# Expert down-projection made directly in token-row layout, with its bias added on the TensorEngine and a shorter tile pipeline

A Trainium2 kernel in raw Bass, reviewed for correctness before it was run.

## The reference

~~~python
import numpy as np
import jax
import jax.numpy as jnp
def _softmax(x, axis=-1):
    return jax.nn.softmax(x, axis=axis)
def _gelu(x):
    return jax.nn.gelu(x, approximate=True)
def _silu(x):
    return jax.nn.silu(x)
def _sigmoid(x):
    return jax.nn.sigmoid(x)
def _layernorm(x, axis=-1, eps=1e-05):
    m = jnp.mean(x, axis=axis, keepdims=True)
    v = jnp.var(x, axis=axis, keepdims=True)
    return (x - m) / jnp.sqrt(v + eps)
def _scatter_add(tgt, idx, src, axis=0):
    return tgt.at[idx].add(src)
def _segment_sum(src, seg, n):
    return jax.ops.segment_sum(src, seg, n)
kernel_name = 'mk_metaformer_d2_conv_nchw512_r4_cc1b7e'
def setup_inputs(seed: int=0):
    np.random.seed(seed)
    _w = jnp.asarray
    def _rec_inputs():
        import jax
        import jax.numpy as jnp
        _gk = jax.random.key(seed)
        x = -7.109e-05 + 0.9999 * jax.random.normal(jax.random.fold_in(_gk, 1), (2, 128, 64, 64), jnp.float32)
        return x
    x = _rec_inputs()
    def _L0_conv_setup():
        import jax, jax.numpy as jnp
        import numpy as np
        B, C, H, W = (2, 128, 64, 64)
        EPS = 1e-05
        def _dwconv(x, k):
            return jax.lax.conv_general_dilated(x, k, window_strides=(1, 1), padding='VALID', dimension_numbers=('NCHW', 'OIHW', 'NCHW'), feature_group_count=x.shape[1])
        def _bn_relu(y, gamma, beta):
            m = jnp.mean(y, axis=(0, 2, 3), keepdims=True)
            v = jnp.var(y, axis=(0, 2, 3), keepdims=True)
            yn = (y - m) * jax.lax.rsqrt(v + EPS)
            return jax.nn.relu(yn * gamma.reshape(1, -1, 1, 1) + beta.reshape(1, -1, 1, 1))
        key = jax.random.key(seed)
        ks = jax.random.split(key, 11)
        inp = {'x': jax.random.normal(ks[0], (B, C, H, W), dtype=jnp.float32), 'w1': jax.random.normal(ks[1], (C, 1, H, 1), dtype=jnp.float32) * 0.05, 'w2': jax.random.normal(ks[2], (C, 1, 1, W), dtype=jnp.float32) * 0.05, 'g1': jax.random.uniform(ks[3], (C,), dtype=jnp.float32) + 0.5, 'b1': jax.random.normal(ks[4], (C,), dtype=jnp.float32) * 0.1, 'g2': jax.random.uniform(ks[5], (C,), dtype=jnp.float32) + 0.5, 'b2': jax.random.normal(ks[6], (C,), dtype=jnp.float32) * 0.1, 'lw1': jax.random.normal(ks[7], (2 * C, C), dtype=jnp.float32) * 0.02, 'lb1': jax.random.normal(ks[8], (2 * C,), dtype=jnp.float32) * 0.02, 'lw2': jax.random.normal(ks[9], (C, 2 * C), dtype=jnp.float32) * 0.02, 'lb2': jax.random.normal(ks[10], (C,), dtype=jnp.float32) * 0.02}
        return inp
    _L0_conv_all = _L0_conv_setup()
    _L0_conv_in = {k: v for k, v in _L0_conv_all.items() if k in ('w1', 'w2', 'g1', 'b1', 'g2', 'b2', 'lw1', 'lb1', 'lw2', 'lb2')}
    del _L0_conv_all
    def _L0_ffn_setup():
        import jax, jax.numpy as jnp
        import numpy as np
        TOP_K = 2
        def _moe_forward(x, Wr, br, W1, b1, W2, b2):
            leading = x.shape[:-1]
            d = x.shape[-1]
            E = Wr.shape[0]
            xf = x.reshape(-1, d)
            N = xf.shape[0]
            logits = xf @ Wr.T + br
            routing = jax.nn.softmax(logits, axis=-1)
            sel_w, sel_idx = jax.lax.top_k(routing, TOP_K)
            sel_w = sel_w / jnp.sum(sel_w, axis=-1, keepdims=True)
            combine = jnp.zeros((N, E), dtype=xf.dtype).at[jnp.arange(N)[:, None], sel_idx].add(sel_w)
            h = jax.nn.gelu(jnp.einsum('nd,edf->enf', xf, W1) + b1[:, None, :])
            y = jnp.einsum('enf,efd->end', h, W2) + b2[:, None, :]
            out = jnp.einsum('ne,end->nd', combine, y)
            return out.reshape(*leading, d)
        key = jax.random.key(seed)
        ks = jax.random.split(key, 7)
        d_model, d_ff, E = (128, 512, 8)
        B, S = (2, 512)
        std = 0.02
        return {'x': jax.random.normal(ks[0], (B, S, d_model), dtype=jnp.float32), 'Wr': jax.random.normal(ks[1], (E, d_model), dtype=jnp.float32) * std, 'br': jnp.zeros((E,), dtype=jnp.float32), 'W1': jax.random.normal(ks[2], (E, d_model, d_ff), dtype=jnp.float32) * (1.0 / np.sqrt(d_model)), 'b1': jnp.zeros((E, d_ff), dtype=jnp.float32), 'W2': jax.random.normal(ks[3], (E, d_ff, d_model), dtype=jnp.float32) * (1.0 / np.sqrt(d_ff)), 'b2': jnp.zeros((E, d_model), dtype=jnp.float32)}
    _L0_ffn_all = _L0_ffn_setup()
    _L0_ffn_in = {k: v for k, v in _L0_ffn_all.items() if k in ('Wr', 'br', 'W1', 'b1', 'W2', 'b2')}
    del _L0_ffn_all
    def _L1_conv_setup():
        import jax, jax.numpy as jnp
        import numpy as np
        KERNELS = (1, 3, 5, 7, 9, 11, 13)
        def _maxpool_same(x, k):
            if k == 1:
                return x
            return jax.lax.reduce_window(x, -jnp.inf, jax.lax.max, window_dimensions=(1, 1, k, k), window_strides=(1, 1, 1, 1), padding='SAME')
        key = jax.random.key(seed)
        k_x, k_w1, k_b1, k_w2, k_b2 = jax.random.split(key, 5)
        b, c, h, w = (8, 128, 16, 16)
        c16 = c // 16
        x = jax.random.normal(k_x, (b, c, h, w), dtype=jnp.float32)
        w1 = jax.random.normal(k_w1, (c16, c), dtype=jnp.float32) * (1.0 / np.sqrt(c))
        b1 = jax.random.normal(k_b1, (c16,), dtype=jnp.float32) * 0.1
        w2 = jax.random.normal(k_w2, (c, c16), dtype=jnp.float32) * (1.0 / np.sqrt(c16))
        b2 = jax.random.uniform(k_b2, (c,), dtype=jnp.float32, minval=0.0, maxval=6.0)
        return {'x': x, 'w1': w1, 'b1': b1, 'w2': w2, 'b2': b2}
    _L1_conv_all = _L1_conv_setup()
    _L1_conv_in = {k: v for k, v in _L1_conv_all.items() if k in ('w1', 'b1', 'w2', 'b2')}
    del _L1_conv_all
    def _L1_ffn_setup():
        import jax, jax.numpy as jnp
        import numpy as np
        TOP_K = 2
        key = jax.random.key(seed)
        ks = jax.random.split(key, 4)
        B, S, D, H, E = (2, 1024, 128, 512, 8)
        scale_in = 1.0 / np.sqrt(D)
        scale_h = 1.0 / np.sqrt(H)
        return {'x': jax.random.normal(ks[0], (B, S, D), dtype=jnp.float32), 'gate_w': jax.random.normal(ks[1], (D, E), dtype=jnp.float32) * scale_in, 'gate_b': jnp.zeros((E,), dtype=jnp.float32), 'w1': jax.random.normal(ks[2], (E, D, H), dtype=jnp.float32) * scale_in, 'b1': jnp.zeros((E, H), dtype=jnp.float32), 'w2': jax.random.normal(ks[3], (E, H, D), dtype=jnp.float32) * scale_h, 'b2': jnp.zeros((E, D), dtype=jnp.float32)}
    _L1_ffn_all = _L1_ffn_setup()
    _L1_ffn_in = {k: v for k, v in _L1_ffn_all.items() if k in ('gate_w', 'gate_b', 'w1', 'b1', 'w2', 'b2')}
    del _L1_ffn_all
    return {'x': x, 'L0_conv_w1': _L0_conv_in['w1'], 'L0_conv_w2': _L0_conv_in['w2'], 'L0_conv_g1': _L0_conv_in['g1'], 'L0_conv_b1': _L0_conv_in['b1'], 'L0_conv_g2': _L0_conv_in['g2'], 'L0_conv_b2': _L0_conv_in['b2'], 'L0_conv_lw1': _L0_conv_in['lw1'], 'L0_conv_lb1': _L0_conv_in['lb1'], 'L0_conv_lw2': _L0_conv_in['lw2'], 'L0_conv_lb2': _L0_conv_in['lb2'], 'L0_ffn_Wr': _L0_ffn_in['Wr'], 'L0_ffn_br': _L0_ffn_in['br'], 'L0_ffn_W1': _L0_ffn_in['W1'], 'L0_ffn_b1': _L0_ffn_in['b1'], 'L0_ffn_W2': _L0_ffn_in['W2'], 'L0_ffn_b2': _L0_ffn_in['b2'], 'L1_conv_w1': _L1_conv_in['w1'], 'L1_conv_b1': _L1_conv_in['b1'], 'L1_conv_w2': _L1_conv_in['w2'], 'L1_conv_b2': _L1_conv_in['b2'], 'L1_ffn_gate_w': _L1_ffn_in['gate_w'], 'L1_ffn_gate_b': _L1_ffn_in['gate_b'], 'L1_ffn_w1': _L1_ffn_in['w1'], 'L1_ffn_b1': _L1_ffn_in['b1'], 'L1_ffn_w2': _L1_ffn_in['w2'], 'L1_ffn_b2': _L1_ffn_in['b2']}
def reference(x, L0_conv_w1, L0_conv_w2, L0_conv_g1, L0_conv_b1, L0_conv_g2, L0_conv_b2, L0_conv_lw1, L0_conv_lb1, L0_conv_lw2, L0_conv_lb2, L0_ffn_Wr, L0_ffn_br, L0_ffn_W1, L0_ffn_b1, L0_ffn_W2, L0_ffn_b2, L1_conv_w1, L1_conv_b1, L1_conv_w2, L1_conv_b2, L1_ffn_gate_w, L1_ffn_gate_b, L1_ffn_w1, L1_ffn_b1, L1_ffn_w2, L1_ffn_b2):
    import jax
    import jax.numpy as jnp
    def _L0_conv_ref(x, w1, w2, g1, b1, g2, b2, lw1, lb1, lw2, lb2):
        import jax, jax.numpy as jnp
        import numpy as np
        B, C, H, W = (2, 128, 64, 64)
        EPS = 1e-05
        def _dwconv(x, k):
            return jax.lax.conv_general_dilated(x, k, window_strides=(1, 1), padding='VALID', dimension_numbers=('NCHW', 'OIHW', 'NCHW'), feature_group_count=x.shape[1])
        def _bn_relu(y, gamma, beta):
            m = jnp.mean(y, axis=(0, 2, 3), keepdims=True)
            v = jnp.var(y, axis=(0, 2, 3), keepdims=True)
            yn = (y - m) * jax.lax.rsqrt(v + EPS)
            return jax.nn.relu(yn * gamma.reshape(1, -1, 1, 1) + beta.reshape(1, -1, 1, 1))
        b, c, h, w = x.shape
        xl1 = _bn_relu(_dwconv(x, w1), g1, b1)
        xl2 = _bn_relu(_dwconv(x, w2), g2, b2)
        dot_cb = jnp.einsum('bck,bck->cb', xl1[:, :, 0, :], xl2[:, :, :, 0])
        num = dot_cb.reshape(b, c)
        num = num @ lw1.T + lb1
        num = num @ lw2.T + lb2
        num = jax.nn.softmax(num, axis=1)
        return x * num[:, :, None, None]
    def _L0_ffn_ref(x, Wr, br, W1, b1, W2, b2):
        import jax, jax.numpy as jnp
        import numpy as np
        TOP_K = 2
        def _moe_forward(x, Wr, br, W1, b1, W2, b2):
            leading = x.shape[:-1]
            d = x.shape[-1]
            E = Wr.shape[0]
            xf = x.reshape(-1, d)
            N = xf.shape[0]
            logits = xf @ Wr.T + br
            routing = jax.nn.softmax(logits, axis=-1)
            sel_w, sel_idx = jax.lax.top_k(routing, TOP_K)
            sel_w = sel_w / jnp.sum(sel_w, axis=-1, keepdims=True)
            combine = jnp.zeros((N, E), dtype=xf.dtype).at[jnp.arange(N)[:, None], sel_idx].add(sel_w)
            h = jax.nn.gelu(jnp.einsum('nd,edf->enf', xf, W1) + b1[:, None, :])
            y = jnp.einsum('enf,efd->end', h, W2) + b2[:, None, :]
            out = jnp.einsum('ne,end->nd', combine, y)
            return out.reshape(*leading, d)
        return _moe_forward(x, Wr, br, W1, b1, W2, b2)
    def _L1_conv_ref(x, w1, b1, w2, b2):
        import jax, jax.numpy as jnp
        import numpy as np
        KERNELS = (1, 3, 5, 7, 9, 11, 13)
        def _maxpool_same(x, k):
            if k == 1:
                return x
            return jax.lax.reduce_window(x, -jnp.inf, jax.lax.max, window_dimensions=(1, 1, k, k), window_strides=(1, 1, 1, 1), padding='SAME')
        b, c, h, w = x.shape
        n_k = len(KERNELS)
        gap = jnp.mean(x, axis=(2, 3))
        hmid = jax.nn.relu(jnp.einsum('bc,ec->be', gap, w1) + b1)
        score = jnp.einsum('be,ce->bc', hmid, w2) + b2
        s = jax.nn.relu(score)
        q_s = jnp.clip(jnp.floor(jax.lax.stop_gradient(s)), 0, n_k - 2).astype(jnp.int32)
        q_b = q_s + 1
        pools = jnp.stack([_maxpool_same(x, k) for k in KERNELS], axis=2)
        s_out = jnp.take_along_axis(pools, q_s[:, :, None, None, None], axis=2)[:, :, 0]
        b_out = jnp.take_along_axis(pools, q_b[:, :, None, None, None], axis=2)[:, :, 0]
        frac_b = (s - q_s.astype(s.dtype))[:, :, None, None]
        frac_s = (q_b.astype(s.dtype) - s)[:, :, None, None]
        return frac_b * b_out + frac_s * s_out + x
    def _L1_ffn_ref(x, gate_w, gate_b, w1, b1, w2, b2):
        import jax, jax.numpy as jnp
        import numpy as np
        TOP_K = 2
        B, S, D = x.shape
        E = gate_w.shape[1]
        flat_x = x.reshape(-1, D)
        gate_logits = flat_x @ gate_w + gate_b
        raw_weights = jax.nn.softmax(gate_logits, axis=-1)
        top_w, top_idx = jax.lax.top_k(raw_weights, TOP_K)
        one_hot = jax.nn.one_hot(top_idx, E, dtype=flat_x.dtype)
        gate_output = (one_hot * top_w[..., None]).sum(axis=-2)
        h = jax.nn.gelu(jnp.einsum('td,edh->teh', flat_x, w1) + b1, approximate=False)
        expert_out = jnp.einsum('teh,ehd->ted', h, w2) + b2
        combined = jnp.einsum('ted,te->td', expert_out, gate_output)
        return combined.reshape(B, S, -1)
    def _gn(v, G=32, eps=1e-05):
        B_, C_, H_, W_ = v.shape
        g = v.reshape(B_, G, C_ // G, H_, W_)
        m = jnp.mean(g, axis=(2, 3, 4), keepdims=True)
        s = jnp.var(g, axis=(2, 3, 4), keepdims=True)
        return ((g - m) / jnp.sqrt(s + eps)).reshape(v.shape)
    def _ln_c(v, eps=1e-06):
        m = jnp.mean(v, axis=1, keepdims=True)
        s = jnp.var(v, axis=1, keepdims=True)
        return (v - m) / jnp.sqrt(s + eps)
    def _ln_t(v, eps=1e-05):
        m = jnp.mean(v, axis=-1, keepdims=True)
        s = jnp.var(v, axis=-1, keepdims=True)
        return (v - m) / jnp.sqrt(s + eps)
    def _to_tokens(v):
        B_, C_, H_, W_ = v.shape
        return v.reshape(B_, C_, H_ * W_).transpose(0, 2, 1)
    def _from_tokens(t, like):
        B_, C_, H_, W_ = like.shape
        return t.transpose(0, 2, 1).reshape(B_, C_, H_, W_)
    x = x + _L0_conv_ref(_ln_c(x), L0_conv_w1, L0_conv_w2, L0_conv_g1, L0_conv_b1, L0_conv_g2, L0_conv_b2, L0_conv_lw1, L0_conv_lb1, L0_conv_lw2, L0_conv_lb2)
    t = _to_tokens(x)
    t = t + _L0_ffn_ref(_ln_t(t), L0_ffn_Wr, L0_ffn_br, L0_ffn_W1, L0_ffn_b1, L0_ffn_W2, L0_ffn_b2)
    x = _from_tokens(t, x)
    x = x + _L1_conv_ref(_ln_c(x), L1_conv_w1, L1_conv_b1, L1_conv_w2, L1_conv_b2)
    t = _to_tokens(x)
    t = t + _L1_ffn_ref(_ln_t(t), L1_ffn_gate_w, L1_ffn_gate_b, L1_ffn_w1, L1_ffn_b1, L1_ffn_w2, L1_ffn_b2)
    x = _from_tokens(t, x)
    return x
_drawn_inputs = setup_inputs
def setup_inputs(seed=0):
    import zlib
    import numpy as np
    out = dict(_drawn_inputs(seed))
    spreads = {'L0_ffn_br': (0.0, 0.1),
     'L0_ffn_b1': (0.0, 0.1),
     'L0_ffn_b2': (0.0, 0.1),
     'L1_ffn_gate_b': (0.0, 0.494),
     'L1_ffn_b1': (0.0, 0.8),
     'L1_ffn_b2': (0.0, 0.555)}
    factors = {'L0_conv_w1': 9.415,
     'L0_conv_w2': 11.219,
     'L0_conv_g1': 3.623,
     'L0_conv_b1': 5.53,
     'L0_conv_g2': 3.778,
     'L0_conv_b2': 21.026,
     'L0_conv_lb1': 64.0,
     'L0_conv_lb2': 40.974,
     'L1_conv_w1': 2.799}
    for name, (base, spread) in spreads.items():
        noise = np.random.default_rng([zlib.crc32(name.encode()), seed]).standard_normal(out[name].shape)
        drawn = base * np.exp(spread * noise) if base else spread * noise
        out[name] = jnp.asarray(drawn.astype(out[name].dtype))
    for name, factor in factors.items():
        out[name] = (out[name] * factor).astype(out[name].dtype)
    return out
~~~

## The kernel before

This version passed the check below.

Parts that the change does not touch are left out, as marked.

~~~python
from contextlib import ExitStack
import numpy as np
import concourse.bass as bass
from concourse import mybir
ALU = mybir.AluOpType
ACT = mybir.ActivationFunctionType
AX = mybir.AxisListType
F32 = mybir.dt.float32
BF16 = mybir.dt.bfloat16
I32 = mybir.dt.int32
U32 = mybir.dt.uint32
P = 128
IMAGES, SIDE = 2, 64
TOKENS = SIDE * SIDE
BLOCKS = TOKENS // P
GROUP = 4
GROUPS = BLOCKS // GROUP
EXPERTS, CHOICES, HIDDEN = 8, 2, 512
CHUNKS = HIDDEN // P
PAIRS = CHOICES * TOKENS
SLOTS = 256
HALVES = SLOTS // P
TILES = (PAIRS - EXPERTS) // SLOTS + EXPERTS
EMPTY = 2 * PAIRS
RING = 4
QUARTERS = 4
KERNELS = 7
BANDS = 3
SHARED = SIDE * 3 // 4
UNITS = 4
BIAS = CHUNKS + 1
PEEL = 7
W_AHEAD = 3
G_AHEAD = 4
AHEAD = G_AHEAD + 1
RUNS = [(0, 1), (2, 3)]
WHEN = [
# ... lines 38 to 65 left out
class Tile:
    def __init__(self, unit, j, i=None):
        self.s, self.i = unit * TILES + j, i
        run = next(r for r in RUNS if unit in r)
        self.first, self.last = run[0] * TILES, (run[-1] + 1) * TILES - 1
        self.loop_unit, self.loop_at = unit, j
    def at(self, d=0):
        if self.i is not None:
            return self.loop_unit, self.i * RING + (self.loop_at + d)
        return divmod(self.s + d, TILES)
    def has(self, d=0):
        return self.i is not None or self.first <= self.s + d <= self.last
    def old(self, d):
        return self.s + d >= 0
    def done(self, d=0, per=1, part=None):
        n = (self.s + d) * per + (per if part is None else part)
        return n if self.i is None else self.i * (RING * per) + n
    def slot(self, n, d=0):
        return (self.s + d) % n
    def landed(self, d=0, each=1):
        n = ((self.s + d) // RING + 1) * 16 * each
        return n if self.i is None else self.i * (16 * each) + n
def tile_steps(eng, unit, step, between):
    def insert(j):
        if j in between:
            between[j]()
    j = 0
    while j < TILES + 2 * ends_run(unit):
        if j < TILES:
            insert(j)
        end = min([p for p in between if p > j] + [TILES - AHEAD])
        if j >= PEEL and end - j >= 2 * RING:
            times = (end - j) // RING
            with eng.Fori(0, times) as i:
                for k in range(RING):
                    step(Tile(unit, j + k, i))
            j += times * RING
        else:
            step(Tile(unit, j))
            j += 1
    insert(TILES)
def begins_run(u):
    return any(u == r[0] for r in RUNS)
def ends_run(u):
    return any(u == r[-1] for r in RUNS)
def plan(u, **work):
    found = {}
    for at, name, *args in WHEN[u]:
        if name in work:
            before = found.get(at)
            found[at] = (lambda before=before, f=work[name], args=args: (before and before(), f(*args)))
    return found
def build(nc, x, L0_conv_w1, L0_conv_w2, L0_conv_g1, L0_conv_b1, L0_conv_g2, L0_conv_b2, L0_conv_lw1, L0_conv_lb1,
          L0_conv_lw2, L0_conv_lb2, L0_ffn_Wr, L0_ffn_br, L0_ffn_W1, L0_ffn_b1, L0_ffn_W2, L0_ffn_b2, L1_conv_w1,
          L1_conv_b1, L1_conv_w2, L1_conv_b2, L1_ffn_gate_w, L1_ffn_gate_b, L1_ffn_w1, L1_ffn_b1, L1_ffn_w2,
          L1_ffn_b2, out):
    with ExitStack() as ctx:
        def sb(name, shape, dt=F32):
            return ctx.enter_context(nc.sbuf_tensor(name, shape, dt))
        def ps(name, shape, dt=F32):
            return ctx.enter_context(nc.psum_tensor(name, shape, dt))
        def sem(name):
            return ctx.enter_context(nc.semaphore(name))
        xn_rows = [nc.dram_tensor(f"xn_rows{u}", [TOKENS, P], F32).ap() for u in range(UNITS)]
        bias_rows = nc.dram_tensor("bias_rows", [2, EXPERTS, P, BIAS], F32).ap()
        y_rows = [nc.dram_tensor(f"y_rows{u}", [PAIRS, P], F32).ap() for u in range(UNITS)]
# ... lines 132 to 200 left out
        lines = shared[:, 12 * P:14 * P].rearrange("p (k b s) -> p k b s", k=2, b=IMAGES)
        hot_blocks = sb("hot_blocks", [P, TILES * HALVES * BLOCKS])
        place_b = sb("place_b", [P, 2, CHOICES, BLOCKS], BF16)
        tile_cmp = sb("tile_cmp", [P, TILES, EXPERTS])
        tile_e = sb("tile_e", [P, TILES])
        rows_f = sb("rows_f", [P, 2, TILES * HALVES])
        tile_expert = [sb(f"tile_expert{i}", [P, TILES], I32) for i in range(2)]
        tile_rows = [sb(f"tile_rows{i}", [P, TILES, 2, HALVES]) for i in range(2)]
        gap_parts = sb("gap_parts", [P, GROUPS])
        gap = sb("gap", [P, 1])
        mix_h = sb("mix_h", [EXPERTS, 1])
        mix_s = sb("mix_s", [P, 4])
        mix_hot = sb("mix_hot", [P, 3, KERNELS])
        g_slot = sb("g_slot", [P, RING, HALVES], U32)
        s_slot = sb("s_slot", [P, RING, HALVES], U32)
        b_slot = sb("b_slot", [P, RING, BIAS])
        xg = sb("xg", [P, RING, HALVES, P])
        xT = sb("xT", [P, 2, SLOTS])
        w1s = sb("w1s", [P, RING, HIDDEN])
        w2s = sb("w2s", [P, RING, CHUNKS, P])
        hT = sb("hT", [P, 2, CHUNKS, SLOTS])
        yT = sb("yT", [P, 2, SLOTS])
        yr = sb("yr", [P, RING, HALVES, P])
        def one_hots(u, k):
            lanes = shared if k == 0 else hT if u == 0 else work[1]
            blocks = hot_blocks if k == 0 else work[2]
            if lanes is hT:
                lanes = hT[:].rearrange("p a c s -> p (a c s)")
            return (lanes[:, 0:P * BLOCKS // 2].bitcast(BF16).rearrange("p (q t) -> p q t", t=BLOCKS),
                    blocks[:, 0:TILES * HALVES * BLOCKS].bitcast(BF16).rearrange("p (a q t) -> p a q t", a=2, t=BLOCKS))
        xT_ps = ps("xT_ps", [P, 512])
        h_ps = [ps(f"h_ps{i}", [P, 2, SLOTS]) for i in range(2)]
        yT_ps = ps("yT_ps", [P, 512])
        yr_ps = ps("yr_ps", [P, 4, P])
        turn_ps = ps("turn_ps", [P, 2, 512])
        acc_ps = ps("acc_ps", [P, 512])
        s_par = sem("params_loaded")
        s_x = [[sem(f"image{b}_part{q}_loaded") for q in range(2)] for b in range(IMAGES)]
        s_const = sem("constants_made")
        s_own = sem("vector_steps")
        s_bias = sem("biases_stored")
        s_bias_in = sem("biases_gathered")
        s_turned = sem("turn_bank_filled")
# ... lines 244 to 259 left out
        s_hot = sem("one_hots_ready")
        s_hot_used = sem("one_hots_used")
        s_g_idx = sem("gather_rows_set")
        s_gath = [sem(f"gathered{i}") for i in range(RING)]
        s_w = [sem(f"weights_loaded{i}") for i in range(RING)]
        s_xt_ps = sem("x_turned")
        s_xt_sb = sem("x_turned_copied")
        s_h_ps = sem("hidden_made")
        s_h_sb = sem("hidden_activated")
        s_y_ps = sem("expert_out_made")
        s_y_sb = sem("expert_out_copied")
        s_yr_ps = sem("out_rows_turned")
        s_yr_sb = sem("out_rows_copied")
        s_scat = [sem(f"scattered{i}") for i in range(RING)]
        s_begun = sem("indirect_dmas_begun")
        s_buf = sem("work_buffers_free")
        s_y_in = [[sem(f"outputs{u}_quarter{q}_loaded") for q in range(QUARTERS)] for u in range(UNITS)]
        s_shared = sem("last_outputs_times_shares")
        s_done = sem("output_stored")
        W1 = [L0_ffn_W1, L1_ffn_w1]
        W2 = [L0_ffn_W2, L1_ffn_w2]
        small = [
            (conv_w[:, 0, :], L0_conv_w1.rearrange("c a h b -> c (a h b)")),
            (conv_w[:, 1, :], L0_conv_w2.rearrange("c a b w -> c (a b w)")),
            (gamma[:, 0:1], L0_conv_g1.rearrange("(c a) -> c a", a=1)),
            (gamma[:, 1:2], L0_conv_g2.rearrange("(c a) -> c a", a=1)),
            (beta[:, 0:1], L0_conv_b1.rearrange("(c a) -> c a", a=1)),
            (beta[:, 1:2], L0_conv_b2.rearrange("(c a) -> c a", a=1)),
            (lw1[:, 0, :], L0_conv_lw1[0:P, :]),
            (lw1[:, 1, :], L0_conv_lw1[P:2 * P, :]),
            (lw2[:, :, :], L0_conv_lw2.rearrange("c (a j) -> c a j", a=2)),
# ... lines 291 to 296 left out
            (router_b[:, 1, :], L1_ffn_gate_b.partition_broadcast(P)),
            (bias1[0][:, :, :], L0_ffn_b1.rearrange("e (p c) -> p e c", c=CHUNKS)),
            (bias1[1][:, :, :], L1_ffn_b1.rearrange("e (p c) -> p e c", c=CHUNKS)),
            (bias2[0][:, :], L0_ffn_b2),
            (bias2[1][:, :], L1_ffn_b2),
            (mix_w1[:, :], L1_conv_w1),
            (mix_w2[:, :], L1_conv_w2),
            (mix_b1[:, :], L1_conv_b1.rearrange("(c a) -> c a", a=1)),
            (mix_b2[:, :], L1_conv_b2.rearrange("(c a) -> c a", a=1)),
        ]
        IDENT, CONSTS = 2, 15
        BANKS = (4 * GROUPS + 3 + 5) + UNITS * (GROUPS + 2) + IMAGES * (2 * GROUPS + 2) + IMAGES * GROUPS
        def quarter(q):
            return slice(q * BLOCKS // QUARTERS, (q + 1) * BLOCKS // QUARTERS)
        def groups_of(*quarters):
            return [g for q in quarters for g in range(q * GROUPS // QUARTERS, (q + 1) * GROUPS // QUARTERS)]
        def banks_read(eng, n):
            for i in range(2):
                eng.wait_ge(s_freed[i], (n + 1 - i) // 2 + 1)
        block = ctx.enter_context(nc.Block())
        @block.sync
        def _(sp):
            def load_weights(t, d):
                unit, at = t.at(d)
                layer, i = divmod(unit, IMAGES)
                if t.old(d - RING):
                    sp.wait_ge(s_y_sb, t.done(d - RING))
                e = sp.value_load(tile_expert[i][0:1, bass.ds(at, 1)], min_val=0, max_val=EXPERTS - 1)
                s = t.slot(RING, d)
                sp.dma_start(w1s[:, s, :], W1[layer][bass.ds(e, 1)].rearrange("a d f -> (a d) f")) \
                    .then_inc(s_w[s], 16)
                sp.dma_start(b_slot[:, s, :], bias_rows[layer][bass.ds(e, 1)].rearrange("a p n -> (a p) n")) \
                    .then_inc(s_w[s], 16)
                sp.dma_start(w2s[:, s, :, :], W2[layer][bass.ds(e, 1)].rearrange("a (p c) d -> (a p) c d", c=CHUNKS)) \
                    .then_inc(s_w[s], 16)
            def store_normalised(u):
                for q in range(QUARTERS):
                    sp.wait_ge(s_xn, u * QUARTERS + q + 1)
                    sp.dma_start(xn_rows[u].rearrange("(p t) c -> p t c", t=BLOCKS)[:, quarter(q), :],
                                 work_tok[0][:, quarter(q), :]).then_inc(s_xn_st[u], 16)
            def first_gathers(u):
                t = Tile(u, 0)
                for d in range(G_AHEAD):
                    sp.wait_ge(s_gath[t.slot(RING, d)], t.landed(d, HALVES))
            def load_outputs(u, *quarters):
                if quarters[0] == 0:
                    last = Tile(u, TILES - 1)
                    for d in range(RING):
                        sp.wait_ge(s_scat[last.slot(RING, -d)], last.landed(-d, HALVES))
                    sp.wait_ge(s_buf, u + 1)
                for q in quarters:
                    for k in range(CHOICES):
                        sp.dma_start(work_tok[1 + k][:, quarter(q), :],
                                     y_rows[u].rearrange("(k p t) c -> k p t c", k=CHOICES, t=BLOCKS)[k][:, quarter(q), :]) \
                            .then_inc(s_y_in[u][q], 16)
            def store_image(b):
                for q in range(QUARTERS):
                    part = slice(q * TOKENS // QUARTERS, (q + 1) * TOKENS // QUARTERS)
                    banks_read(sp, BANKS - (IMAGES - b) * GROUPS + (q + 1) * GROUPS // QUARTERS)
                    sp.dma_start(out[b].rearrange("c h w -> c (h w)")[:, part], state[b][:, part]).then_inc(s_done, 16)
            def weights(u):
                if begins_run(u):
                    sp.wait_ge(s_experts, u + 1)
                    for d in range(W_AHEAD):
                        load_weights(Tile(u, 0), d)
                def step(t):
                    if t.has(W_AHEAD):
                        if t.i is None and t.at(W_AHEAD) == (u + 1, 0):
                            sp.wait_ge(s_experts, u + 2)
                        load_weights(t, W_AHEAD)
                tile_steps(sp, u, step, plan(u, route_store=store_normalised, first_gathers=first_gathers, outputs=load_outputs,
                                             last_store=store_image))
            for b in range(IMAGES):
                for q in range(2):
                    h = TOKENS // 2
                    sp.dma_start(state[b][:, q * h:(q + 1) * h],
                                 x[b].rearrange("c h w -> c (h w)")[:, q * h:(q + 1) * h]).then_inc(s_x[b][q], 16)
            for to, source in small:
                sp.dma_start(to, source).then_inc(s_par, 16)
            sp.wait_ge(s_bias_in, 1)
            sp.dma_start(bias_rows.rearrange("l e p n -> p l e n"), bias[:]).then_inc(s_bias, 16)
            store_normalised(0)
            sp.wait_ge(s_bias, 16)
            for u in range(UNITS):
                weights(u)
            sp.wait_ge(s_done, 16 * QUARTERS * IMAGES)
        @block.gpsimd
        def _(pool):
            big = dict(allow_small_or_imprecise_dtypes=True)
            pool.memset(ident[:], 0.0).then_inc(s_const, 1)
            pool.wait_ge(s_const, 1)
            pool.affine_select(out=ident[:], in_=ident[:], compare_op=ALU.not_equal, fill=1.0, base=0,
                               pattern=[[-1, P]], channel_multiplier=1).then_inc(s_const, 1)
            pool.memset(ones[:], 1.0).then_inc(s_const, 1)
            pool.memset(spread, 0.0).then_inc(s_const, 1)
            pool.memset(resets[:], 1.0).then_inc(s_const, 1)
            pool.wait_ge(s_const, IDENT + 3)
            pool.affine_select(out=before[:], in_=ones[:], compare_op=ALU.is_ge, fill=0.0, base=-1,
                               pattern=[[1, P]], channel_multiplier=-1).then_inc(s_const, 1)
            pool.affine_select(out=spread, in_=spread, compare_op=ALU.not_equal, fill=1.0, base=0,
                               pattern=[[P, IMAGES], [-1, IMAGES], [1, P]], channel_multiplier=-2).then_inc(s_const, 1)
            pool.memset(resets[:, :, 0:1], 0.0).then_inc(s_const, 1)
            pool.iota(lane[:], [[1, P], [0, BLOCKS]], base=0, channel_multiplier=0, **big).then_inc(s_const, 1)
            pool.iota(block_no[:], [[1, TILES * HALVES], [0, BLOCKS]], base=0, channel_multiplier=0, **big).then_inc(s_const, 1)
            pool.iota(tile_no[:], [[1, TILES]], base=0, channel_multiplier=0, **big).then_inc(s_const, 1)
            pool.iota(row_hi[:], [[TOKENS, CHOICES]], base=0, channel_multiplier=BLOCKS, **big).then_inc(s_const, 1)
            pool.iota(row_lo[:], [[1, BLOCKS]], base=1, channel_multiplier=0, **big).then_inc(s_const, 1)
            pool.iota(rank_no[:], [[-1, EXPERTS]], base=EXPERTS, channel_multiplier=0, **big).then_inc(s_const, 1)
            pool.iota(step_no[:], [[1, KERNELS]], base=0, channel_multiplier=0, **big).then_inc(s_const, 1)
            pool.wait_ge(s_par, 16 * len(small))
            for b in range(IMAGES):
# ... lines 408 to 414 left out
            def gather(t, d):
                s = t.slot(RING, d)
                pool.wait_ge(s_g_idx, t.done(d))
                pool.sem_inc(s_begun, 1)
                for h in range(HALVES):
                    pool.indirect_dma_start(xg[:, s, h, :], None, xn_rows[t.at(d)[0]],
                                            bass.IndirectOffsetOnAxis(ap=g_slot[:, s, h:h + 1], axis=0)) \
                        .then_inc(s_gath[s], 16)
            def scatter(t, d):
                s = t.slot(RING, d)
                pool.wait_ge(s_yr_sb, t.done(d))
                pool.sem_inc(s_begun, 1)
                for h in range(HALVES):
                    pool.indirect_dma_start(y_rows[t.at(d)[0]],
                                            bass.IndirectOffsetOnAxis(ap=s_slot[:, s, h:h + 1], axis=0),
                                            yr[:, s, h, :], None, bounds_check=PAIRS - 1, oob_is_err=False) \
                        .then_inc(s_scat[s], 16)
            for u in range(UNITS):
                if begins_run(u):
                    pool.wait_ge(s_xn_st[u], 16 * QUARTERS)
                    for d in range(G_AHEAD):
                        gather(Tile(u, 0), d)
                def step(t):
                    if t.has(G_AHEAD):
                        if t.i is None and t.at(G_AHEAD) == (u + 1, 0):
                            pool.wait_ge(s_xn_st[u + 1], 16 * QUARTERS)
                        gather(t, G_AHEAD)
                    if t.has(-2):
                        scatter(t, -2)
                tile_steps(pool, u, step, plan(u))
            for q in range(QUARTERS):
                pool.wait_ge(s_y_in[UNITS - 1][q], 16 * CHOICES)
                rows = work_tok[CHOICES][:, quarter(q), :]
                pool.tensor_tensor(rows, rows, share[(UNITS - 1) % IMAGES][:, CHOICES - 1, quarter(q)].unsqueeze(2)
                                   .to_broadcast([P, BLOCKS // QUARTERS, P]), ALU.mult).then_inc(s_shared, 1)
        @block.scalar
        def _(act):
            turned = Count(s_turned, act)
            def next_bank():
                s = turned.n % 2
# ... lines 455 to 457 left out
            def to_tokens(b, *parts):
                for g in [g for part in parts for g in range(part * GROUPS // 2, (part + 1) * GROUPS // 2)]:
                    s, bank = next_bank()
                    act.activation(tok[b][:, g * GROUP:(g + 1) * GROUP, :], bank.rearrange("p (t c) -> p t c", t=GROUP),
                                   ACT.Copy).then_inc(s_freed[s], 1)
            def copy_group(dst, g, sums=None):
                s, bank = next_bank()
                more = {} if sums is None else dict(accum_out=sums[:, g:g + 1])
                act.activation(dst[:, g * 512:(g + 1) * 512], bank, ACT.Copy, **more).then_inc(s_freed[s], 1)
            def to_channels(dst, *parts, sums=None):
                for g in groups_of(*parts):
                    copy_group(dst, g, sums)
            def set_gather(t, d):
                unit, at = t.at(d)
                act.activation(g_slot[:, t.slot(RING, d), :], tile_rows[unit % 2][:, bass.ds(at, 1), 0, :]
                               .rearrange("p a h -> p (a h)"), ACT.Copy).then_inc(s_g_idx, 1)
            def copy_x(t, d):
                act.wait_ge(s_xt_ps, t.done(d))
                if t.old(d - 2):
                    act.wait_ge(s_h_ps, t.done(d - 2, 2))
                act.activation(xT[:, t.slot(2, d), :], xT_ps[:, 0:SLOTS], ACT.Copy).then_inc(s_xt_sb, 1)
            def activate(t):
                s = t.slot(2)
                unit, at = t.at()
                if t.old(-2):
                    act.wait_ge(s_y_ps, t.done(-2))
                func = ACT.Gelu if unit // IMAGES else ACT.Gelu_apprx_tanh
                for c in range(CHUNKS):
                    if c % 2 == 0:
                        act.wait_ge(s_h_ps, t.done(0, 2, c // 2 + 1))
                    ins = act.activation(hT[:, s, c, :], h_ps[c // 2][:, c % 2, :], func,
                                         bias=b_slot[:, t.slot(RING), c:c + 1])
                    if c % 2:
                        ins.then_inc(s_h_sb, 1)
            def copy_y(t, d):
                s = t.slot(2, d)
                act.wait_ge(s_y_ps, t.done(d))
                if t.old(d - 2):
                    act.wait_ge(s_yr_ps, t.done(d - 2))
                act.activation(yT[:, s, :], yT_ps[:, 0:SLOTS], ACT.Identity,
                               bias=b_slot[:, t.slot(RING, d), CHUNKS:BIAS]) \
                    .then_inc(s_y_sb, 1)
            def copy_rows(t, d):
                s = t.slot(RING, d)
                unit, at = t.at(d)
                if t.old(d - RING):
                    act.wait_ge(s_scat[s], t.landed(d - RING, HALVES))
                act.activation(s_slot[:, s, :], tile_rows[unit % 2][:, bass.ds(at, 1), 1, :]
                               .rearrange("p a h -> p (a h)"), ACT.Copy)
                act.wait_ge(s_yr_ps, t.done(d))
                act.activation(yr[:, s, :, :], yr_ps[:, 0:HALVES, :], ACT.Copy).then_inc(s_yr_sb, 1)
            def route_exp(u):
                act.wait_ge(s_exp_in, 2 + u)
                act.activation(prob[:], za[:], ACT.Exp).then_inc(s_exp, 1)
                turned.n += 2
            def route_turn(u, *parts):
                to_tokens(u % IMAGES, *parts)
            def route_rows(u, *parts):
                if parts[0] == 0:
                    if u:
                        act.wait_ge(s_xn_st[u - 1], 16 * QUARTERS)
                    act.wait_ge(s_stats, IMAGES + u + 1)
                for part in parts:
                    for t in range(BLOCKS)[quarter(part)]:
                        ins = act.activation(work_tok[0][:, t, :], tok[u % IMAGES][:, t, :], ACT.Identity,
                                             bias=shift[:, t:t + 1], scale=rstd[:, t:t + 1])
                    ins.then_inc(s_xn, 1)
            def mix_state(b, *parts):
# ... lines 526 to 532 left out
            def tiles(u):
                if begins_run(u):
                    act.wait_ge(s_rows, u + 1)
                    for d in range(G_AHEAD):
                        set_gather(Tile(u, 0), d)
                    copy_x(Tile(u, 0), 0)
                    set_gather(Tile(u, 0), G_AHEAD)
                def step(t):
                    if t.has(1):
                        copy_x(t, 1)
                    if t.has(AHEAD):
                        if t.i is None and t.at(AHEAD) == (u + 1, 0):
                            act.wait_ge(s_rows, u + 2)
                        set_gather(t, AHEAD)
                    if t.has(0):
                        activate(t)
                    if t.has(-1):
                        copy_y(t, -1)
                    if t.has(-2):
                        copy_rows(t, -2)
                tile_steps(act, u, step, plan(u, route_turn=route_turn, route_exp=route_exp, mix_state=mix_state, mix_norm=mix_norm,
                                              route_rows=route_rows, mix_score=mix_score, last_turn=last_turn))
            for b in range(IMAGES):
                to_tokens(b, 0, 1)
            for b in range(IMAGES):
                act.wait_ge(s_stats, b + 1)
                for g in range(GROUPS + 1):
                    if g < GROUPS:
                        if g % 2:
                            for t in range(g * GROUP, (g + 1) * GROUP):
                                ins = act.activation(tok[b][:, t, :], tok[b][:, t, :], ACT.Identity,
                                                     bias=first_shift[b][:, t:t + 1], scale=first_rstd[b][:, t:t + 1])
                            ins.then_inc(s_ln_odd, 1)
                    if g:
                        copy_group(work[b], g - 1)
            turned.n += 3
            act.wait_ge(s_exp_in, 1)
            act.activation(soft[:, 1, :], soft[:, 0, :], ACT.Exp, bias=soft_s[:, 1:2], accum_out=soft_s[:, 2:3]) \
                .then_inc(s_exp, 1)
            turned.n += 5
# ... lines 573 to 579 left out
        def _(pe):
            used = [0]
            def use():
# ... lines 583 to 585 left out
                return turn_ps[:, n % 2, :]
            def turn_blocks(source, group, to_tokens=True):
                bank = use()
                for k in range(GROUP):
                    t = group * GROUP + k
                    mm = pe.transpose(bank[:, k * P:(k + 1) * P], source(t), ident[:])
                mm.then_inc(s_turned, 1)
            def channel(b):
                return lambda t: state[b][:, t * P:(t + 1) * P]
# ... lines 595 to 599 left out
            def route_products(u, *parts):
# ... lines 601 to 606 left out
                if parts[-1] == 1:
                    mm.then_inc(s_acc, 1)
            def route_slots(u):
                wait_ready()
                for lhs in (before, ones):
                    bank = use()
                    pe.matmul(bank[:, 0:EXPERTS * BLOCKS], lhs[:], chosen_any[:].rearrange("p e t -> p (e t)"),
                              start=True, stop=True).then_inc(s_turned, 1)
            def route_invert(u, k):
                pe.wait_ge(s_acc_free, 2 * u + 2)
                n = TILES * HALVES
                pe.wait_ge(s_hot, u * CHOICES + k + 1)
                hot_lane, hot_block = one_hots(u, k)
                for t in range(BLOCKS):
                    mm = pe.matmul(acc_ps[:, 0:2 * n], hot_lane[:, :, t], hot_block[:, :, :, t]
                                   .rearrange("p a q -> p (a q)"), start=(k == 0 and t == 0),
                                   stop=(k == CHOICES - 1 and t == BLOCKS - 1))
                mm.then_inc(s_hot_used, 1)
            ready = [0]
            def wait_ready():
                ready[0] += 1
                pe.wait_ge(s_ready, ready[0])
            def turn_x(t, d):
                pe.wait_ge(s_gath[t.slot(RING, d)], t.landed(d, HALVES))
                if t.old(d - 1):
                    pe.wait_ge(s_xt_sb, t.done(d - 1))
                for h in range(HALVES):
                    mm = pe.transpose(xT_ps[:, h * P:(h + 1) * P], xg[:, t.slot(RING, d), h, :], ident[:])
                mm.then_inc(s_xt_ps, 1)
            def up(t):
                pe.wait_ge(s_xt_sb, t.done())
                pe.wait_ge(s_w[t.slot(RING)], t.landed(0, 3))
                for c in range(CHUNKS):
                    if c % 2 == 0 and t.old(-1):
                        pe.wait_ge(s_h_sb, t.done(-1, 2, c // 2 + 1))
                    mm = pe.matmul(h_ps[c // 2][:, c % 2, :], w1s[:, t.slot(RING), c:HIDDEN:CHUNKS],
                                   xT[:, t.slot(2), :], start=True, stop=True)
                    if c % 2:
                        mm.then_inc(s_h_ps, 1)
            def down(t, d):
                s = t.slot(2, d)
                if t.old(d - 1):
                    pe.wait_ge(s_y_sb, t.done(d - 1))
                for c in range(CHUNKS):
                    if c % 2 == 0:
                        pe.wait_ge(s_h_sb, t.done(d, 2, c // 2 + 1))
                    mm = pe.matmul(yT_ps[:, 0:SLOTS], w2s[:, t.slot(RING, d), c, :], hT[:, s, c, :],
                                   start=(c == 0), stop=(c == CHUNKS - 1))
                mm.then_inc(s_y_ps, 1)
            def turn_y(t, d):
                s = t.slot(2, d)
                pe.wait_ge(s_y_sb, t.done(d))
                if t.old(d - 1):
                    pe.wait_ge(s_yr_sb, t.done(d - 1))
                for h in range(HALVES):
                    mm = pe.transpose(yr_ps[:, h, :], yT[:, s, h * P:(h + 1) * P], ident[:])
                mm.then_inc(s_yr_ps, 1)
            def mix_state(b, *parts):
                turn_back(lambda t: tok[b][:, t, :], groups_of(*parts))
            def mix_norm(b, *parts):
                turn_back(lambda t: work_tok[0][:, t, :], groups_of(*parts))
            def mix_score(b):
                wait_ready()
                bank = use()
                pe.matmul(bank[0:EXPERTS, 0:1], mix_w1T[:], gap[:], start=True, stop=True).then_inc(s_turned, 1)
                wait_ready()
                bank = use()
                pe.matmul(bank[:, 0:1], mix_w2T[:], mix_h[:], start=True, stop=True).then_inc(s_turned, 1)
            def last_turn(b):
                turn_back(lambda t: tok[b][:, t, :])
            def tiles(u):
                if begins_run(u):
                    turn_x(Tile(u, 0), 0)
                def step(t):
                    if t.has(1):
                        turn_x(t, 1)
                    if t.has(0):
                        up(t)
                    if t.has(-1):
                        down(t, -1)
                    if t.has(-2):
                        turn_y(t, -2)
                tile_steps(pe, u, step, plan(u, route_turn=route_turn, route_products=route_products,
                                             route_slots=route_slots,
                                             route_invert=route_invert, mix_state=mix_state, mix_norm=mix_norm, mix_score=mix_score,
                                             last_turn=last_turn))
            ln = [0]
            def turn_back(source, groups=range(GROUPS)):
                for g in groups:
                    ln[0] += 1
                    pe.wait_ge(s_ln, ln[0])
                    turn_blocks(source, g)
            pe.wait_ge(s_const, IDENT)
            for b in range(IMAGES):
                for g in range(GROUPS):
# ... lines 702 to 716 left out
            for j in range(2):
                pe.transpose(bank[:, j * P:(j + 1) * P], lw1[:, j, :], ident[:])
                mm = pe.transpose(bank[:, (2 + j) * P:(3 + j) * P], lw2[:, j, :], ident[:])
            mm.then_inc(s_turned, 1)
            bank = use()
            pe.transpose(bank[0:EXPERTS, 0:P], gate_w[:], ident[:])
# ... lines 723 to 729 left out
            for layer in range(2):
                mm = pe.transpose(bank[:, layer * EXPERTS:(layer + 1) * EXPERTS], router[:, layer, :],
                                  ident[0:EXPERTS, 0:EXPERTS])
            mm.then_inc(s_turned, 1)
            pe.wait_ge(s_const, CONSTS)
            wait_ready()
            bank = use()
            for row in range(IMAGES):
                for b in range(IMAGES):
                    mm = pe.matmul(bank[:, row:row + 1], spread[:, row, b, :], dots[:, b:b + 1],
                                   start=(b == 0), stop=(b == IMAGES - 1))
            mm.then_inc(s_turned, 1)
            wait_ready()
            bank = use()
            for j in range(2):
                mm = pe.matmul(bank[:, j * IMAGES:(j + 1) * IMAGES], lw1T[:, j, :], gates[:, 0, :], start=True, stop=True)
            mm.then_inc(s_turned, 1)
            wait_ready()
            bank = use()
            for j in range(2):
                mm = pe.matmul(bank[:, 0:IMAGES], lw2T[:, j, :], hid[:, j, :], start=(j == 0), stop=(j == 1))
            mm.then_inc(s_turned, 1)
            wait_ready()
            bank = use()
            pe.transpose(bank[0:IMAGES, 0:P], gates[:, 1, :], ident[:]).then_inc(s_turned, 1)
            wait_ready()
            bank = use()
            pe.transpose(bank[:, 0:IMAGES], soft[:, 2, :], ident[0:IMAGES, 0:IMAGES]).then_inc(s_turned, 1)
            route_turn(0, 0, 1)
            route_products(0, 0, 1)
# ... lines 760 to 1124 left out
_INS = ['x', 'L0_conv_w1', 'L0_conv_w2', 'L0_conv_g1', 'L0_conv_b1', 'L0_conv_g2', 'L0_conv_b2', 'L0_conv_lw1',
# ... lines 1126 to 1128 left out
def kernel(**inputs):
# ... lines 1130 to 1133 left out
    for name in _INS:
        a = np.ascontiguousarray(inputs[name])
        arrays[f"in_{name}"] = a
        args[name] = nc.dram_tensor(f"in_{name}", a.shape, mybir.dt.from_np(a.dtype), kind="ExternalInput").ap()
    out = nc.dram_tensor("out_0", (IMAGES, P, SIDE, SIDE), F32, kind="ExternalOutput").ap()
# ... lines 1139 to 1142 left out
~~~

## The change

The second expert matmul now uses the activated hidden chunk as the stationary operand and `w2s` as the moving one, so its result arrives in PSUM with token slots on partitions. This removes the transposed output `yT`, its ScalarE copy and the two transposes back. The output bias `b2` is loaded per tile into `b2_row` and added by a one-row matmul against `ones_row` that closes each accumulation group. The freed PSUM bank becomes a second row bank, and copying and scattering move one step earlier, so a run needs one drain step instead of two.

~~~diff
--- before.py
+++ after.py
@@ -89,9 +89,9 @@
     def insert(j):
         if j in between:
             between[j]()
     j = 0
-    while j < TILES + 2 * ends_run(unit):
+    while j < TILES + ends_run(unit):
         if j < TILES:
             insert(j)
         end = min([p for p in between if p > j] + [TILES - AHEAD])
         if j >= PEEL and end - j >= 2 * RING:
@@ -218,9 +218,10 @@
         xT = sb("xT", [P, 2, SLOTS])
         w1s = sb("w1s", [P, RING, HIDDEN])
         w2s = sb("w2s", [P, RING, CHUNKS, P])
         hT = sb("hT", [P, 2, CHUNKS, SLOTS])
-        yT = sb("yT", [P, 2, SLOTS])
+        b2_row = sb("b2_row", [1, RING, P])
+        ones_row = sb("ones_row", [1, P])
         yr = sb("yr", [P, RING, HALVES, P])
         def one_hots(u, k):
             lanes = shared if k == 0 else hT if u == 0 else work[1]
             blocks = hot_blocks if k == 0 else work[2]
@@ -229,10 +230,9 @@
             return (lanes[:, 0:P * BLOCKS // 2].bitcast(BF16).rearrange("p (q t) -> p q t", t=BLOCKS),
                     blocks[:, 0:TILES * HALVES * BLOCKS].bitcast(BF16).rearrange("p (a q t) -> p a q t", a=2, t=BLOCKS))
         xT_ps = ps("xT_ps", [P, 512])
         h_ps = [ps(f"h_ps{i}", [P, 2, SLOTS]) for i in range(2)]
-        yT_ps = ps("yT_ps", [P, 512])
-        yr_ps = ps("yr_ps", [P, 4, P])
+        yr_ps = [ps(f"yr_ps{i}", [P, 4, P]) for i in range(2)]
         turn_ps = ps("turn_ps", [P, 2, 512])
         acc_ps = ps("acc_ps", [P, 512])
         s_par = sem("params_loaded")
         s_x = [[sem(f"image{b}_part{q}_loaded") for q in range(2)] for b in range(IMAGES)]
@@ -265,11 +265,9 @@
         s_xt_ps = sem("x_turned")
         s_xt_sb = sem("x_turned_copied")
         s_h_ps = sem("hidden_made")
         s_h_sb = sem("hidden_activated")
-        s_y_ps = sem("expert_out_made")
-        s_y_sb = sem("expert_out_copied")
-        s_yr_ps = sem("out_rows_turned")
+        s_yr_ps = sem("out_rows_made")
         s_yr_sb = sem("out_rows_copied")
         s_scat = [sem(f"scattered{i}") for i in range(RING)]
         s_begun = sem("indirect_dmas_begun")
         s_buf = sem("work_buffers_free")
@@ -277,8 +275,9 @@
         s_shared = sem("last_outputs_times_shares")
         s_done = sem("output_stored")
         W1 = [L0_ffn_W1, L1_ffn_w1]
         W2 = [L0_ffn_W2, L1_ffn_w2]
+        B2 = [L0_ffn_b2, L1_ffn_b2]
         small = [
             (conv_w[:, 0, :], L0_conv_w1.rearrange("c a h b -> c (a h b)")),
             (conv_w[:, 1, :], L0_conv_w2.rearrange("c a b w -> c (a b w)")),
             (gamma[:, 0:1], L0_conv_g1.rearrange("(c a) -> c a", a=1)),
@@ -303,9 +302,9 @@
             (mix_w2[:, :], L1_conv_w2),
             (mix_b1[:, :], L1_conv_b1.rearrange("(c a) -> c a", a=1)),
             (mix_b2[:, :], L1_conv_b2.rearrange("(c a) -> c a", a=1)),
         ]
-        IDENT, CONSTS = 2, 15
+        IDENT, CONSTS = 2, 16
         BANKS = (4 * GROUPS + 3 + 5) + UNITS * (GROUPS + 2) + IMAGES * (2 * GROUPS + 2) + IMAGES * GROUPS
         def quarter(q):
             return slice(q * BLOCKS // QUARTERS, (q + 1) * BLOCKS // QUARTERS)
         def groups_of(*quarters):
@@ -319,17 +318,18 @@
             def load_weights(t, d):
                 unit, at = t.at(d)
                 layer, i = divmod(unit, IMAGES)
                 if t.old(d - RING):
-                    sp.wait_ge(s_y_sb, t.done(d - RING))
+                    sp.wait_ge(s_yr_ps, t.done(d - RING))
                 e = sp.value_load(tile_expert[i][0:1, bass.ds(at, 1)], min_val=0, max_val=EXPERTS - 1)
                 s = t.slot(RING, d)
                 sp.dma_start(w1s[:, s, :], W1[layer][bass.ds(e, 1)].rearrange("a d f -> (a d) f")) \
                     .then_inc(s_w[s], 16)
                 sp.dma_start(b_slot[:, s, :], bias_rows[layer][bass.ds(e, 1)].rearrange("a p n -> (a p) n")) \
                     .then_inc(s_w[s], 16)
                 sp.dma_start(w2s[:, s, :, :], W2[layer][bass.ds(e, 1)].rearrange("a (p c) d -> (a p) c d", c=CHUNKS)) \
                     .then_inc(s_w[s], 16)
+                sp.dma_start(b2_row[:, s, :], B2[layer][bass.ds(e, 1)]).then_inc(s_w[s], 16)
             def store_normalised(u):
                 for q in range(QUARTERS):
                     sp.wait_ge(s_xn, u * QUARTERS + q + 1)
                     sp.dma_start(xn_rows[u].rearrange("(p t) c -> p t c", t=BLOCKS)[:, quarter(q), :],
@@ -387,11 +387,12 @@
             pool.wait_ge(s_const, 1)
             pool.affine_select(out=ident[:], in_=ident[:], compare_op=ALU.not_equal, fill=1.0, base=0,
                                pattern=[[-1, P]], channel_multiplier=1).then_inc(s_const, 1)
             pool.memset(ones[:], 1.0).then_inc(s_const, 1)
+            pool.memset(ones_row[:], 1.0).then_inc(s_const, 1)
             pool.memset(spread, 0.0).then_inc(s_const, 1)
             pool.memset(resets[:], 1.0).then_inc(s_const, 1)
-            pool.wait_ge(s_const, IDENT + 3)
+            pool.wait_ge(s_const, IDENT + 4)
             pool.affine_select(out=before[:], in_=ones[:], compare_op=ALU.is_ge, fill=0.0, base=-1,
                                pattern=[[1, P]], channel_multiplier=-1).then_inc(s_const, 1)
             pool.affine_select(out=spread, in_=spread, compare_op=ALU.not_equal, fill=1.0, base=0,
                                pattern=[[P, IMAGES], [-1, IMAGES], [1, P]], channel_multiplier=-2).then_inc(s_const, 1)
@@ -438,10 +439,10 @@
                     if t.has(G_AHEAD):
                         if t.i is None and t.at(G_AHEAD) == (u + 1, 0):
                             pool.wait_ge(s_xn_st[u + 1], 16 * QUARTERS)
                         gather(t, G_AHEAD)
-                    if t.has(-2):
-                        scatter(t, -2)
+                    if t.has(-1):
+                        scatter(t, -1)
                 tile_steps(pool, u, step, plan(u))
             for q in range(QUARTERS):
                 pool.wait_ge(s_y_in[UNITS - 1][q], 16 * CHOICES)
                 rows = work_tok[CHOICES][:, quarter(q), :]
@@ -479,34 +480,26 @@
             def activate(t):
                 s = t.slot(2)
                 unit, at = t.at()
                 if t.old(-2):
-                    act.wait_ge(s_y_ps, t.done(-2))
+                    act.wait_ge(s_yr_ps, t.done(-2))
                 func = ACT.Gelu if unit // IMAGES else ACT.Gelu_apprx_tanh
                 for c in range(CHUNKS):
                     if c % 2 == 0:
                         act.wait_ge(s_h_ps, t.done(0, 2, c // 2 + 1))
                     ins = act.activation(hT[:, s, c, :], h_ps[c // 2][:, c % 2, :], func,
                                          bias=b_slot[:, t.slot(RING), c:c + 1])
                     if c % 2:
                         ins.then_inc(s_h_sb, 1)
-            def copy_y(t, d):
-                s = t.slot(2, d)
-                act.wait_ge(s_y_ps, t.done(d))
-                if t.old(d - 2):
-                    act.wait_ge(s_yr_ps, t.done(d - 2))
-                act.activation(yT[:, s, :], yT_ps[:, 0:SLOTS], ACT.Identity,
-                               bias=b_slot[:, t.slot(RING, d), CHUNKS:BIAS]) \
-                    .then_inc(s_y_sb, 1)
             def copy_rows(t, d):
                 s = t.slot(RING, d)
                 unit, at = t.at(d)
                 if t.old(d - RING):
                     act.wait_ge(s_scat[s], t.landed(d - RING, HALVES))
                 act.activation(s_slot[:, s, :], tile_rows[unit % 2][:, bass.ds(at, 1), 1, :]
                                .rearrange("p a h -> p (a h)"), ACT.Copy)
                 act.wait_ge(s_yr_ps, t.done(d))
-                act.activation(yr[:, s, :, :], yr_ps[:, 0:HALVES, :], ACT.Copy).then_inc(s_yr_sb, 1)
+                act.activation(yr[:, s, :, :], yr_ps[t.slot(2, d)][:, 0:HALVES, :], ACT.Copy).then_inc(s_yr_sb, 1)
             def route_exp(u):
                 act.wait_ge(s_exp_in, 2 + u)
                 act.activation(prob[:], za[:], ACT.Exp).then_inc(s_exp, 1)
                 turned.n += 2
@@ -546,11 +539,9 @@
                         set_gather(t, AHEAD)
                     if t.has(0):
                         activate(t)
                     if t.has(-1):
-                        copy_y(t, -1)
-                    if t.has(-2):
-                        copy_rows(t, -2)
+                        copy_rows(t, -1)
                 tile_steps(act, u, step, plan(u, route_turn=route_turn, route_exp=route_exp, mix_state=mix_state, mix_norm=mix_norm,
                                               route_rows=route_rows, mix_score=mix_score, last_turn=last_turn))
             for b in range(IMAGES):
                 to_tokens(b, 0, 1)
@@ -634,9 +625,9 @@
                     mm = pe.transpose(xT_ps[:, h * P:(h + 1) * P], xg[:, t.slot(RING, d), h, :], ident[:])
                 mm.then_inc(s_xt_ps, 1)
             def up(t):
                 pe.wait_ge(s_xt_sb, t.done())
-                pe.wait_ge(s_w[t.slot(RING)], t.landed(0, 3))
+                pe.wait_ge(s_w[t.slot(RING)], t.landed(0, 4))
                 for c in range(CHUNKS):
                     if c % 2 == 0 and t.old(-1):
                         pe.wait_ge(s_h_sb, t.done(-1, 2, c // 2 + 1))
                     mm = pe.matmul(h_ps[c // 2][:, c % 2, :], w1s[:, t.slot(RING), c:HIDDEN:CHUNKS],
@@ -644,23 +635,18 @@
                     if c % 2:
                         mm.then_inc(s_h_ps, 1)
             def down(t, d):
                 s = t.slot(2, d)
-                if t.old(d - 1):
-                    pe.wait_ge(s_y_sb, t.done(d - 1))
-                for c in range(CHUNKS):
-                    if c % 2 == 0:
-                        pe.wait_ge(s_h_sb, t.done(d, 2, c // 2 + 1))
-                    mm = pe.matmul(yT_ps[:, 0:SLOTS], w2s[:, t.slot(RING, d), c, :], hT[:, s, c, :],
-                                   start=(c == 0), stop=(c == CHUNKS - 1))
-                mm.then_inc(s_y_ps, 1)
-            def turn_y(t, d):
-                s = t.slot(2, d)
-                pe.wait_ge(s_y_sb, t.done(d))
-                if t.old(d - 1):
-                    pe.wait_ge(s_yr_sb, t.done(d - 1))
+                rows = yr_ps[s]
+                if t.old(d - 2):
+                    pe.wait_ge(s_yr_sb, t.done(d - 2))
                 for h in range(HALVES):
-                    mm = pe.transpose(yr_ps[:, h, :], yT[:, s, h * P:(h + 1) * P], ident[:])
+                    for c in range(CHUNKS):
+                        if h == 0 and c % 2 == 0:
+                            pe.wait_ge(s_h_sb, t.done(d, 2, c // 2 + 1))
+                        pe.matmul(rows[:, h, :], hT[:, s, c, h * P:(h + 1) * P], w2s[:, t.slot(RING, d), c, :],
+                                  start=(c == 0), stop=False)
+                    mm = pe.matmul(rows[:, h, :], ones_row[:], b2_row[:, t.slot(RING, d), :], start=False, stop=True)
                 mm.then_inc(s_yr_ps, 1)
             def mix_state(b, *parts):
                 turn_back(lambda t: tok[b][:, t, :], groups_of(*parts))
             def mix_norm(b, *parts):
@@ -683,10 +669,8 @@
                     if t.has(0):
                         up(t)
                     if t.has(-1):
                         down(t, -1)
-                    if t.has(-2):
-                        turn_y(t, -2)
                 tile_steps(pe, u, step, plan(u, route_turn=route_turn, route_products=route_products,
                                              route_slots=route_slots,
                                              route_invert=route_invert, mix_state=mix_state, mix_norm=mix_norm, mix_score=mix_score,
                                              last_turn=last_turn))
~~~

## The check

The check is the build for the chip, then a run in the instruction-level simulator with its race detector on. The run must end, and the outputs must be finite and agree with the reference within bounds. The ways it can end:

A. it passes
B. a data race: two accesses to the same memory (SBUF, PSUM or DRAM) that nothing orders, a PSUM bank conflict among them
C. a semaphore race: a wait that different increments can meet, or an increment or clear that is not ordered with a wait and can change what the wait sees
D. deadlock or hang: instructions wait on each other for ever, whether the build finds the cycle, the simulator stops, or the run times out
E. NaN or inf turns up in an output or on the way
F. wrong values: finite, but they differ from the reference by more than the check allows
G. a read of memory that was never written or still holds another tile's data, or an access out of bounds
H. the build refuses the kernel: no space, an operand or instruction that the hardware rules do not allow, or a check of the builder such as low-precision accumulation
I. the chip stops the program with an error

## The review, before the run

**Product and layout.** `up` takes columns `c:HIDDEN:CHUNKS`, so partition p of chunk c is hidden unit 4p+c. `w2s` is loaded with `(p c) d`, the same order. `pe.matmul(rows[:, h, :], hT[:, s, c, h * P:(h + 1) * P], w2s[...])` contracts hidden units and gives [128 slots, 128 channels]. That is what the transpose delivered, so `yr` and the scatter indices still match. The bias matmul has K=1: ones [1,128] against `b2_row` [1,128] puts b2[d] in every row. All operands are F32.

**Accumulation bits.** Two groups share a bank, and the Trainium skill's PSUM page says a starting matmul clears written-bits over the whole bank without touching data. The h=0 group is closed by its bias matmul before h=1 starts, so nothing accumulates there afterwards. `h_ps` already uses this pattern.

**PSUM space and reuse.** Banks are xT 1, h 2, yr 2, turn 2 and acc 1, which makes 8. Bank `t%2` is rewritten only after `pe.wait_ge(s_yr_sb, t.done(d - 2))`. ScalarE reads the other bank meanwhile. RING is even, so parity survives the `Fori` bodies.

**`hT`.** `activate(t)` overwrites the slot that `down(t-2)` read and waits `s_yr_ps, t.done(-2)`. That increment sits on the last matmul of h=1, after both passes over `hT`.

**Weights ring.** `load_weights` for tile n waits for `s_yr_ps` of n-4, which covers `w1s`, `w2s` and `b2_row`. ScalarE's reads of `b_slot` are covered because `down` waited on both `s_h_sb` halves first. Bias column `CHUNKS` is now simply unread.

**Counts.**
- `s_w`: four DMAs of 16 per tile against `t.landed(0, 4)`, which is 64 per slot turn. Tile n+4 cannot add to it before PE has consumed tile n.
- `s_yr_ps`, `s_yr_sb`: one increment each per tile, 78 per run, with `done` counting the same.
- `s_const`: 2, then 4 memsets (wait `IDENT + 4` = 6), then 10 more, which makes 16 = `CONSTS`. PE passes `pe.wait_ge(s_const, CONSTS)` before any tile, so `ones_row` is ready.

**Drain.** TILES = 8184//256 + 8 = 39. At j = 39 of units 1 and 3, `t.has(-1)` holds and `t.has(0)` does not. PE, ScalarE and GpSimd each finish tile 38. Tile(2,0) has no `-1`, so nothing runs twice. Looped steps lie between 7 and 33, so offset -1 stays inside the unit.

**Deadlock.**
- PE step t needs ScalarE only through step t-1: `s_xt_sb` of t, `s_h_sb` of t-1, and `s_yr_sb` of t-3 from step t-2.
- ScalarE step t needs PE step t and `s_scat` of t-5, which GpSimd issues in step t-4.
- GpSimd step t needs ScalarE step t, as before, since copy and scatter moved together.
- SP step t now needs PE step t, where it used to need ScalarE step t.

No cross-engine wait reaches a later step than before, so the inserted routing work keeps its order. The count on `s_begun` still contains the same operations at each even value. At odd values a scatter stands where a gather did, gated by the same ScalarE step.

**Other rings.** `xg` and `g_slot` reuse is unchanged: `set_gather(t+5)` follows `copy_x(t+1)`. `yr` and `s_slot` are guarded by `s_scat` at `landed(d - RING)`.

**Instruction legality.** K=1 in fp32 resembles the existing K=2 transpose of `soft[:, 2, :]`. The 512-byte load `B2[layer][bass.ds(e, 1)]` uses the dynamic index form of its neighbours.

**Least trust: SBUF space.** `yT` gave back 2 KiB per partition. `b2_row` takes 4·128·4 = 2 KiB, because a one-partition tensor still reserves its bytes on every partition. `ones_row` adds 512 B, so the net is +512 B in a kernel that already aliases buffers. The full allocation list is not shown. A second, smaller doubt is a hidden VectorE reference to a removed name or an intermediate `s_const` value.

Chances: A 0.86, B 0.02, C 0.01, D 0.02, E 0.01, F 0.02, G 0.01, H 0.04, I 0.01.

Forecast: A

## The result

The version passed the check. It also gave the right result on a Trainium2 chip.

## Why

The version passed the check and gave the right result on a chip. No run with a part left out is shown, so the reasons below come from the code. The slips named were not run.

**Accumulation in a shared bank.** Both halves of a tile lie in one bank of `yr_ps`. The Trainium skill's page "PSUM — Partial Sum Buffer" says a starting matmul clears the written-bits of its whole bank, on the quadrants it writes, and that this clearing leaves data alone. The loops are `for h in range(HALVES):` outside and `for c in range(CHUNKS):` inside, and the bias matmul closes half 0 before half 1 starts. With the loops exchanged, half 1's start would fall inside half 0's sum, and half 0's next matmul would overwrite instead of add. A bias matmul with `start=True` would replace the product by the bias.

**Row banks.** `down` writes `yr_ps[s]` after `pe.wait_ge(s_yr_sb, t.done(d - 2))`, and `copy_rows` reads the same parity through `yr_ps[t.slot(2, d)]`. The wait two tiles back is right because there are two banks. With one bank, the same wait would let TensorE write tile n while ScalarE still read tile n-1.

**`hT` and the weights ring.** `s_yr_ps` now frees the hidden buffer (`act.wait_ge(s_yr_ps, t.done(-2))`) and the weight slots (`sp.wait_ge(s_yr_ps, t.done(d - RING))`). The increment follows the `h` loop, so it comes with the last matmul of half 1, after both passes over `hT` and `w2s` and the last read of `b2_row`. Put on half 0, it would have released memory that half 1 still reads. `b_slot` is covered too: `down` waits for both `s_h_sb` increments of its tile, and these follow ScalarE's bias reads.

**Counts.**
- Four weight DMAs of 16 per tile meet `t.landed(0, 4)`, 64 per turn of a slot. Had 3 stayed, the second turn would have asked for 96 where 128 are due, and `up` could start before its weights had landed.
- GpSimd makes 2 + 4 + 10 = 16 increments of `s_const`. The wait `IDENT + 4` = 6 covers the full `resets` memset before the partial one. At 5 it would not.
- `s_yr_ps` and `s_yr_sb` rise once per tile, 39 per unit.

**Drain.** A run now ends with one step past its last tile. At j = 39 of a run's last unit, `t.has(-1)` holds and `t.has(0)` does not, so `down`, `copy_rows` and `scatter` finish tile 38. At the next run's first step `t.has(-1)` is false, so nothing is done twice. With no extra step, the last scatter would never be issued and `load_outputs` would wait on `s_scat` for ever.

**Progress.** In step t, TensorE needs ScalarE's work only through step t-1: `copy_x` of tile t, `activate` of tile t-1, and `copy_rows` of tile t-3 from step t-2. ScalarE needs TensorE's step t and GpSimd's step t-4. GpSimd needs ScalarE's step t. SP's step t needs TensorE's step t and loads weights for step t+3. None of these waits points forward, so they close no cycle; the waits of the inserted routing work are partly in lines left out.

**Space.** PSUM stays at 8 banks. SBUF grows by 512 B per partition: 2 KiB of `yT` goes, while `b2_row` takes 2 KiB and `ones_row` 512 B. The successful build shows that this fits.

The evidence does not settle how much SBUF remains, how close the outputs came to the bounds, or what the change did to the run time.

## On a chip

The skill's PSUM page says the chip does not guard the accumulation rules: a group whose bits another group clears gives wrong numbers and no error, so only a comparison of values shows it. Such a comparison was made on a Trainium2 chip and came out right. For other timings between the engines, the safety rests on the waits in the code.

## The review in hindsight

The forecast was right. The deciding step was to follow the release signal to its place: "That increment sits on the last matmul of h=1, after both passes over `hT`." One semaphore took over the work of two, and its position settles the hidden buffer, the weight slots and the bias row together.

The step through each engine ("No cross-engine wait reaches a later step than before") closed the deadlock question for the printed tile steps. The sentence "The h=0 group is closed by its bias matmul before h=1 starts" and the layout check closed the wrong-values one.

Its place of least trust, SBUF space, was worked to a net 512 B and left as a small chance of refusal, which was fair. No real flaw in the reasoning appears.

## What to carry to other kernels

When one semaphore replaces several, list every buffer it now frees, and check that its increment fires no earlier than the completion of the last read of each. When two accumulation groups share a PSUM bank, check that the first is complete before the second one's starting matmul, since that start clears the written-bits of the whole bank on the quadrants it writes. When a DMA, a memset or a pipeline stage is added or removed, recount every threshold fed by it and the drain steps at the end of a run.
